# A change to a kernel

A Trainium2 kernel in Tile. Each change is traced through the code before it is run; then its result is given, and at the end why.

## The inputs

The reference program's inputs, by name, type and shape:

~~~text
x: float32 [1, 128, 256]
ctx_768: float32 [1, 12544, 192]
L0_xattn_Wq: float32 [256, 256]
L0_xattn_bq: float32 [256]
L0_xattn_Wk: float32 [192, 256]
L0_xattn_bk: float32 [256]
L0_xattn_Wv: float32 [192, 256]
L0_xattn_bv: float32 [256]
L0_xattn_W1: float32 [256, 512]
L0_xattn_b1: float32 [512]
L0_xattn_W2: float32 [512, 256]
L0_xattn_b2: float32 [256]
L0_attn_c_attn_w: float32 [256, 768]
L0_attn_c_attn_b: float32 [768]
L0_attn_c_proj_w: float32 [256, 256]
L0_attn_c_proj_b: float32 [256]
L0_ffn_Wg: float32 [256, 8]
L0_ffn_bg: float32 [8]
L0_ffn_W1: float32 [8, 256, 1024]
L0_ffn_b1: float32 [8, 1024]
L0_ffn_W2: float32 [8, 1024, 256]
L0_ffn_b2: float32 [8, 256]
L1_xattn_Wq: float32 [256, 1024]
L1_xattn_Wk: float32 [192, 1024]
L1_xattn_Wv: float32 [192, 1024]
L1_xattn_Wo: float32 [1024, 256]
L1_xattn_bo: float32 [256]
L1_attn_W: float32 [256, 256]
L1_ffn_router_kernel_DE: float32 [256, 8]
L1_ffn_kernel_gating_EDF: float32 [8, 256, 512]
L1_ffn_kernel_up_EDF: float32 [8, 256, 512]
L1_ffn_kernel_down_EFD: float32 [8, 512, 256]
~~~

## The kernel

This version passes the check below. Parts that the changes do not touch are left out, as marked.

~~~python
from contextlib import ExitStack, contextmanager
import concourse.bass as bass
import concourse.tile as tile
from concourse import mybir
from concourse.masks import make_identity
from concourse._compat import with_exitstack
F32 = mybir.dt.float32
AF = mybir.ActivationFunctionType
ALU = mybir.AluOpType
AX = mybir.AxisListType
P = 128
D = 256
C = 192
SK = 12544
NH = 16
NE = 8
KB = 512
SB = 1024
# ... lines 19 to 25 left out
def perceiver(ctx: ExitStack, tc: tile.TileContext, a: dict, out: bass.AP):
    nc = tc.nc
    const = ctx.enter_context(tc.tile_pool(name="const", bufs=1))
    ring = ctx.enter_context(tc.tile_pool(name="ring", bufs=RING))
    xp = ctx.enter_context(tc.tile_pool(name="xp", bufs=2))
    small = ctx.enter_context(tc.tile_pool(name="small", bufs=4))
    banks = {}
    @contextmanager
    def psum_pool(name, w):
        with tc.tile_pool(name=name, bufs=2, space=bass.MemoryType.PSUM) as pool:
            banks["pool"], banks["w"] = pool, w
            yield pool
    def ps_s(name):
        return banks["pool"].tile([P, 2, KB], F32, tag="s", name=name)
    def ps_w(name):
        return banks["pool"].tile([P, KB], F32, tag="w", name=name, bufs=banks["w"])
    def slot(name):
# ... lines 43 to 48 left out
    ps_wide, ps_t, ps_mm = ps_s, ps_w, ps_w
# ... lines 50 to 54 left out
    def context_weight(pool, name, ap):
        n = ap.shape[1]
        lo = pool.tile([P, n], F32, tag=name + "_lo", name=name + "_lo")
        hi = pool.tile([P, n], F32, tag=name + "_hi", name=name + "_hi")
        nc.sync.dma_start(lo, ap[0:P, :])
        nc.sync.dma_start(hi[0:64, :], ap[P:C, :])
        nc.sync.dma_start(hi[64:P, :], ap[P:C, :])
        return lo, hi
    ident = const.tile([P, P], F32, name="ident")
    make_identity(nc, ident)
    ones = const.tile([P, P], F32, name="ones")
# ... lines 66 to 94 left out
    def add_row(ps, off, n, start=False, rows=rows):
# ... lines 96 to 99 left out
    def layernorm(x, name, bank=None):
        stats = small.tile([P, nc.vector.BN_STATS_DIM], F32, tag="bnst", name=name + "_st")
        nc.vector.bn_stats(stats, x)
        mv = small.tile([P, nc.vector.BN_AGGR_DIM], F32, tag="bnmv", name=name + "_mv")
        nc.vector.bn_aggr(mv, stats)
        std = small.tile([P, 1], F32, tag="std", name=name + "_std")
        nc.scalar.activation(std, mv[:, 1:2], AF.Sqrt, bias=eps)
        if bank is None:
            table(AF.Exp, name + "_table")
        rstd = small.tile([P, 1], F32, tag="rstd", name=name + "_rstd")
        nc.vector.reciprocal(rstd, std)
        xn = xp.tile([P, D], F32, tag="xn", name=name)
        nc.vector.tensor_scalar(xn, x, mv[:, 0:1], rstd, ALU.subtract, ALU.mult)
        return xn, transposed(xp, xn, 2, name + "T", tag="xnT", bank=bank)
    def transposed(pool, t, n, name, tag, bank=None, **kw):
        tT = pool.tile([P, n, P], F32, tag=tag, name=name, **kw)
        for g in range(0, n, 4):
            m = min(4, n - g)
            pt = ps_t(f"{name}_ps{g}") if bank is None else bank
            for i in range(m):
                nc.tensor.transpose(pt[:, i * P : (i + 1) * P], t[:, (g + i) * P : (g + i + 1) * P], ident)
            nc.vector.tensor_copy(tT[:, g : g + m, :].rearrange("p c n -> p (c n)"), pt[:, : m * P])
        return tT
    def residual(x, ps, name):
        y = xp.tile([P, D], F32, tag="x", name=name)
        nc.vector.tensor_tensor(y, ps, x, ALU.add)
        return y
    def normalised(pool, acc, hd, name):
        rden = small.tile([P, NH], F32, tag="rden", name=name + "_rden")
        nc.vector.reciprocal(rden, acc[:, :, hd])
        o = pool.tile([P, NH, hd], F32, tag="o", name=name)
        nc.vector.tensor_tensor(
            o, acc[:, :, 0:hd], rden.unsqueeze(2).to_broadcast([P, NH, hd]), ALU.mult
        )
        return o.rearrange("p h d -> p (h d)")
    NS = (SK + SB - 1) // SB
    def load_context(pool, name, s, bufs, queue=None, place=None):
        k0 = s * SB
        n = min(SB, SK - k0)
        h = n // 2
        if place is None:
            lo = pool.tile([P, SB], F32, tag="ctx_lo", name=name + "_lo", bufs=bufs)
            hi = pool.tile([P, SB // 2], F32, tag="ctx_hi", name=name + "_hi", bufs=bufs)
        else:
            lo, hi = place(name + "_lo"), place(name + "_hi")
        queue = queue or nc.sync
        queue.dma_start(lo[:, :n], a["ctxT"][0:P, k0 : k0 + n])
        for r in range(2):
            queue.dma_start(
# ... lines 149 to 166 stand in the diff
        def tiled():
            for kc in range(h // P):
                ks = slice(kc * P, (kc + 1) * P)
# ... lines 170 to 185 stand in the diff
            nc.tensor.transpose(pt[:, i * P : (i + 1) * P], src[:, i, :], ident)
        return pt[:, : m * P].rearrange("p (m q) -> p m q", q=P)
    def spread_column(dst, col):
        nc.tensor.transpose(dst, col.to_broadcast([P, P]), ident)
    def evacuated(i, dst, src):
        if i:
            nc.scalar.copy(dst, src)
        else:
            nc.vector.tensor_copy(dst, src)
    def router(logits, name, then=None):
        nmax = small.tile([P, 1], F32, tag="r_nmax", name=name + "_nmax")
        nc.vector.tensor_reduce(nmax, logits, AX.X, ALU.max, negate=True)
        pr = small.tile([P, NE], F32, tag="r_e", name=name + "_e")
        nc.scalar.activation(pr, logits, AF.Exp, bias=nmax)
        tot = small.tile([P, 1], F32, tag="r_tot", name=name + "_tot")
        nc.vector.tensor_reduce(tot, pr, AX.X, ALU.add)
        rtot = small.tile([P, 1], F32, tag="r_rtot", name=name + "_rtot")
        nc.vector.reciprocal(rtot, tot)
        if then is not None:
            table(then, name + "_table")
        prob = small.tile([P, NE], F32, tag="r_p", name=name + "_p")
        nc.vector.tensor_scalar(prob, pr, rtot, None, ALU.mult)
        best = []
        for i in range(2):
            m = small.tile([P, 1], F32, tag=f"r_m{i}", name=f"{name}_m{i}")
            nc.vector.tensor_reduce(m, prob, AX.X, ALU.max)
            at = small.tile([P, NE], F32, tag=f"r_at{i}", name=f"{name}_at{i}")
            nc.vector.scalar_tensor_tensor(at, prob, m, rank, ALU.is_equal, ALU.mult)
            first = small.tile([P, 1], F32, tag=f"r_first{i}", name=f"{name}_first{i}")
            nc.vector.tensor_reduce(first, at, AX.X, ALU.max)
            oh = small.tile([P, NE], F32, tag=f"r_oh{i}", name=f"{name}_oh{i}")
            nc.vector.tensor_scalar(oh, at, first, None, ALU.is_equal)
            best.append((m, oh))
            if i == 0:
                rest = small.tile([P, NE], F32, tag="r_rest", name=name + "_rest")
                nc.vector.scalar_tensor_tensor(rest, oh, -2.0, prob, ALU.mult, ALU.add)
                prob = rest
        return best
    def combined(best, ws, scale, name):
        w = small.tile([P, NE], F32, tag="r_w", name=name + "_w")
        nc.vector.tensor_scalar(w, best[0][1], ws[0], None, ALU.mult)
        w2 = small.tile([P, NE], F32, tag="r_w2", name=name + "_w2")
        nc.vector.scalar_tensor_tensor(w2, best[1][1], ws[1], w, ALU.mult, ALU.add)
        w3 = small.tile([P, NE], F32, tag="r_w3", name=name + "_w3")
        nc.vector.tensor_scalar(w3, w2, scale, None, ALU.mult)
        return w3
    with tc.tile_pool(name="l0w", bufs=1) as lw:
        x = xp.tile([P, D], F32, tag="x", name="x0")
        nc.sync.dma_start(x, a["x"][0])
        xwk = context_weight(lw, "xwk", a["L0_xattn_Wk"])
# ... lines 236 to 238 left out
        with tc.tile_pool(name="l0x", bufs=1) as work, ExitStack() as ps0:
            pp = ps0.enter_context(psum_pool("ps0", 2))
            AHEAD, LAG = 4, 13
            NV = 5
# ... lines 243 to 245 left out
            first = [t % per_octet % 10 == 0 for t in range(len(groups))]
# ... lines 247 to 253 left out
            kTs, ps, mx, spreads, kept, os, deferred = {}, {}, {}, {}, {}, {}, {}
            vs = [work.tile([P, 8, 152], F32, name=f"x0_v{i}") for i in range(NV)]
# ... lines 256 to 263 left out
            ctxs = {}
# ... lines 265 to 284 left out
            def pieces(t):
# ... lines 286 to 292 left out
                lo, hi, h = ctxs[m]
# ... lines 294 to 297 left out
                def keys_out(r, src):
                    dst = kTs[m][:, r * h : (r + 1) * h]
# ... lines 300 to 303 left out
                def values_out(r, src):
                    n = h // P
                    dst = v[:, r * n : (r + 1) * n, 0:136].rearrange("p k (h d) -> p k h d", d=17)[:, :, :, 0:16]
                    evacuated(filling, dst, src[:, :h].rearrange("p (k h d) -> p k h d", h=8, d=16))
                def first_half(kind, make, w, evacuate):
                    bank = spare if kind == "v" and m < 2 else None
                    unit = make(f"x0_{kind}{m}", w, ctxs[m], j, bank)
                    tiled, whole, out = work_of[kind]
# ... lines 312 to 328 left out
            def scores(t):
                m, g = groups[t]
                st = [ps_s(f"x0_s{t}_{k}") for k in range(2)]
                for c in range(2):
                    ks = slice((2 * g + c) * P, (2 * g + c + 1) * P)
                    for i in range(4):
                        rs = slice(32 * i, 32 * i + 32)
# ... lines 336 to 358 left out
            def fold(b):
                spreads[b] = work.tile([P, 4, 256], F32, tag="spread", name=f"x0_spread{b}", bufs=2)
                for k in (1, 0):
                    dst, m = spreads[b][:, 2 * k : 2 * k + 2], mx[b][:, k].rearrange("p a (c n) -> p a c n", c=2)
                    if last_of[b] - start_of[b] < 9:
                        nc.vector.tensor_reduce(dst, m.rearrange("p a c n -> p a n c"), AX.X, ALU.max)
                    else:
                        nc.vector.tensor_tensor(dst, m[:, :, 0], m[:, :, 1], ALU.max)
            def range_maximum(b):
                for k in (1, 0):
                    free = last_of[b] + 1 - LAG + 2 >= start_of[b] - 1
                    pt = bank_m(f"x0_mt{b}_1") if k and free else ps_w(f"x0_mt{b}_{k}")
# ... lines 371 to 395 left out
            def shift(engine, t, k, banks, by):
                if banks.stop > banks.start:
                    v = ps[t][k].rearrange("p (a c n) -> p a c n", a=2, c=2)[:, banks]
                    n = banks.stop - banks.start
                    engine.tensor_tensor(v, v, by[:, banks].unsqueeze(2).to_broadcast([P, n, 2, 256]), ALU.add)
# ... lines 401 to 406 left out
            def exponent(t, k):
                nc.scalar.activation(ps[t][k], ps[t][k], AF.Exp)
            def attend(t):
                m, g = groups[t]
                b = range_of[t]
                if first[t]:
                    os[b] = bank_o(f"x0_o{b}")
                p = ps.pop(t)
                v = vs[m % NV]
                for c in range(2):
                    for u in range(2):
                        for i in range(4):
                            n0 = KB * (i % 2) + 256 * c + P * u
                            nc.tensor.matmul(
                                os[b][32 * i : 32 * i + 32, u * P : (u + 1) * P],
                                v[:, 2 * g + c, 17 * (2 * i + u) : 17 * (2 * i + u) + 32],
                                p[i // 2][:, n0 : n0 + P],
                                start=(first[t] and c == 0 and u == 0), stop=(last[t] and c == 1),
                                skip_group_check=True,
                            )
# ... lines 427 to 430 left out
            def gather(b, oT):
                pt = turned(ps_w(f"x0_ot{b}"), oT)
# ... lines 433 to 452 left out
            with tc.manual_schedule():
                tiled, whole, k_out = pieces(0)
# ... lines 455 to 457 left out
                _, xnT = layernorm(x, "ln0", early[:, 0])
# ... lines 459 to 462 left out
                for t in range(len(groups) + LAG + 1):
# ... lines 464 to 485 left out
                    ahead = [f for n in behind(t) for f in pieces(n)]
# ... lines 487 to 512 left out
            with tc.manual_schedule():
# ... lines 514 to 522 left out
                def load_pair(n):
                    hi = slot(f"k0_hi{n}")
                    for s in range(n, min(n + 2, NS)):
                        k0, h = s * SB, min(SB, SK - s * SB) // 2
                        lo = slot(f"k0_lo{s}")
# ... lines 528 to 534 left out
                def first_keys():
                    for s in range(NS):
                        h = pairs[s][2]
                        pk, tiled, whole = project_keys(f"k0_{s}", kw, pairs[s], 0)
# ... lines 539 to 545 left out
                steps = first_keys()
# ... lines 547 to 592 left out
                _, xnT = layernorm(x, "ln1")
# ... lines 594 to 599 left out
        with tc.tile_pool(name="l0a", bufs=1) as work, tc.manual_schedule():
# ... lines 601 to 619 left out
            pv = ps_mm("a0_pv")
# ... lines 621 to 628 left out
            for g in range(2):
                for u in range(2):
                    for i in range(4):
                        rs = slice(32 * i, 32 * i + 32)
# ... lines 633 to 635 left out
            ps = []
# ... lines 637 to 679 left out
    lw = ctx.enter_context(tc.tile_pool(name="l1w", bufs=1))
    wg = weight(lw, "wg", a["L0_ffn_Wg"])
    awT = weight(lw, "awT", a["L1_attn_WT"])
# ... lines 683 to 685 left out
    with tc.tile_pool(name="l0f", bufs=2) as work, tc.manual_schedule():
        experts[2] = expert_weights(2)
        _, xnT = layernorm(x, "ln2")
# ... lines 689 to 702 left out
        def between(e, st):
            hb = work.tile([P, 8, P], F32, tag="hb", name=f"f0_hb{e}")
            b1 = cols[:, COL_B1 + 8 * e : COL_B1 + 8 * e + 8]
            nc.vector.tensor_tensor(hb, st, b1.unsqueeze(2).to_broadcast([P, 8, P]), ALU.add)
# ... lines 707 to 709 left out
        def down(e, hT):
            w2 = experts[e][1]
            py = ps_mm(f"f0_py{e}")
            for f in range(8):
                nc.tensor.matmul(py[:, :D], hT[:, f, :], w2[f // 4][:, f % 4, :], start=(f == 0), stop=(f == 7))
# ... lines 715 to 717 left out
        den = small.tile([P, 1], F32, tag="den", name="f0_den")
        nc.vector.tensor_scalar(den, best[0][0], best[1][0], 1e-6, ALU.add, ALU.add)
        rden = small.tile([P, 1], F32, tag="rden1", name="f0_rden")
# ... lines 721 to 723 left out
        for e in range(NE):
# ... lines 725 to 729 left out
            if e == 0:
                pt = ps_t("f0_weT_ps")
                nc.tensor.transpose(pt[0:NE, 0:P], we, ident)
                weT = lw.tile([NE, P], F32, name="f0_weT")
                nc.vector.tensor_copy(weT, pt[0:NE, 0:P])
            py = down(e, hT)
            if e == 0:
                pb = ps_mm("f0_pb")
                nc.tensor.matmul(pb[:, :D], weT, b2, start=True, stop=True)
                x = residual(x, pb[:, :D], "x3_b")
            if e + 3 < NE:
                experts[e + 3] = expert_weights(e + 3)
            elif e == NE - 1:
                load_pair(10)
                load_pair(12)
            y = xp.tile([P, D], F32, tag="x", name=f"x3_{e}")
            nc.vector.scalar_tensor_tensor(y, py[:, :D], we[:, e : e + 1], x, ALU.mult, ALU.add)
            x = y
            hT = nextT
    with tc.tile_pool(name="l1x", bufs=1) as work:
        ywk = context_weight(work, "ywk", a["L1_xattn_Wk"])
        ywv = context_weight(work, "ywv", a["L1_xattn_Wv"])
        PASSES, LAG = NH // 2, NS + 1
        periods = [(j, s) for j in range(PASSES) for s in range(NS)]
        NP = len(periods)
        ctxs, kTs, vs, ps, mx, sums, spreads, os = {}, {}, {}, {}, {}, {}, {}, {}
        folded, negm, final, ywo = {}, {}, {}, []
        qT = work.tile([P, 8, P], F32, name="x1_qT")
        with tc.manual_schedule():
            ywq = [slot_weight(f"ywq{c}", a["L1_xattn_Wq"][c * P : (c + 1) * P]) for c in range(2)]
            fill(2)
            _, xnT = layernorm(x, "ln3")
            fill(1)
            def queries(j0, j1):
                pq = ps_mm(f"x1_pq{j0}")
                for j in range(j0, j1):
                    for c in range(2):
                        nc.tensor.matmul(
                            pq[:, (j - j0) * P : (j - j0 + 1) * P], ywq[c][:, 0, j * P : (j + 1) * P],
                            xnT[:, c, :], start=(c == 0), stop=(c == 1),
                        )
                nc.vector.tensor_scalar(
                    qT[:, j0:j1, :].rearrange("p j n -> p (j n)"), pq[:, : (j1 - j0) * P], 0.125, None, ALU.mult
                )
            queries(0, 1)
        oT = work.tile([P, 8, P], F32, name="x1_oT")
        def tiles_of(s):
            n = min(SB, SK - s * SB) // P
            return [(0, 4), (4, 4)] if n == 8 else [(0, n)]
# ... lines 779 to 808 stand in the diff
            for i, (c0, n) in enumerate(tiles_of(s)):
                st = ps_s(f"x1_s{t}_{i}")
                for c in range(n):
                    ks = slice((c0 + c) * P, (c0 + c + 1) * P)
                    for u in range(2):
                        rs = slice(64 * u, 64 * u + 64)
                        nc.tensor.matmul(
                            st[:, u, c * P : (c + 1) * P], kTs[t][rs, ks], qT[rs, j, :], start=True, stop=True
                        )
                sts.append(st[:, :, : n * P])
# ... lines 819 to 821 left out
        def keeping(t, sts):
            j, s = periods[t]
            ps[t] = [slot(f"x1_p{t}_{i}") for i in range(len(sts))]
            if s == 0:
                mx[j] = work.tile([P, 2, KB], F32, tag="mx", name=f"x1_mx{j}")
            def copy(i):
                nc.scalar.copy(scores_kept(ps[t][i], sts[i].shape[2] // P), sts[i])
            def maximum(i):
# ... lines 830 to 832 left out
                old = scores_kept(ps[t][0], 4) if s == 0 else mx[j][:, :, : n * P]
                nc.vector.tensor_tensor(mx[j][:, :, : n * P], sts[i], old, ALU.max)
            def first_maximum(i):
                if s or i:
                    n = sts[i].shape[2] // P
                    m = mx[j][:, :, : n * P]
                    old = scores_kept(ps[t][0], 4) if s == 0 else m
                    nc.vector.tensor_tensor(m, scores_kept(ps[t][i], n), old, ALU.max)
            return copy, maximum if j else first_maximum
        def keep(t, sts, between=None):
# ... lines 843 to 849 left out
            if between is not None:
# ... lines 851 to 855 left out
        def fold(j):
            folded[j] = work.tile([P, 2, P], F32, tag="folded", name=f"x1_folded{j}")
            nc.vector.tensor_reduce(folded[j], mx[j].rearrange("p a (c q) -> p a q c", q=P), AX.X, ALU.max)
        def pass_maximum(j):
            pt = turned(ps_w(f"x1_mt{j}"), folded[j])
            negm[j] = small.tile([P, 2], F32, tag="negm", name=f"x1_negm{j}")
            nc.vector.tensor_reduce(negm[j], pt, AX.X, ALU.max, negate=True)
        def pass_spread(j):
            spreads[j] = work.tile([P, 2, P], F32, tag="spread", name=f"x1_spread{j}", bufs=2)
            if j == PASSES - 1:
                final["sums"] = ps_s("x1_sums")
                final["both"] = ps_s("x1_both")
            pb = ps_w(f"x1_mb{j}")
            final["spread"] = pb
# ... lines 870 to 873 left out
        def once(*what):
            new = what not in done
            done.add(what)
            return new
        def shift(t, i, beside=False):
            j, s = periods[t]
            tiles = tiles_of(s)
            if i >= len(tiles) or not once("shift", t, i):
                return
            n = tiles[i][1]
            v = ps[t][i].rearrange("p (a c q) -> p a c q", a=2, q=P)[:, :, :n, :]
            engine, by = nc.gpsimd, spreads[j]
            if beside:
                engine, by = nc.vector, final["spread"][:, : 2 * P].rearrange("p (u q) -> p u q", q=P)
            engine.tensor_tensor(v, v, by.unsqueeze(2).to_broadcast([P, 2, n, P]), ALU.add)
        def shifted(t):
            j, s = periods[t]
            for i in range(2):
                shift(t, i, j == PASSES - 1 and (i == 0 or s == 0))
        def exponent(t, i):
            tiles = tiles_of(periods[t][1])
            if i < len(tiles) and once("exponent", t, i):
                v = scores_kept(ps[t][i], tiles[i][1])
                nc.scalar.activation(v, v, AF.Exp)
# ... lines 898 to 907 stand in the diff
                    for u in range(2):
                        us = slice(64 * u, 64 * u + 64)
                        n0 = KB * u + c * P
                        nc.tensor.matmul(
                            o[us, 0:P], vs[t][:, c0 + c, us], p[:, n0 : n0 + P],
                            start=(c0 + c == 0 and (s == 0 or not whole)),
                            stop=(c0 + c == total - 1 and (s == NS - 1 or not whole)), skip_group_check=True,
                        )
            return o
        def added(t, i):
# ... lines 918 to 921 left out
            p, n = ps[t][i], tiles[i][1]
            if j == PASSES - 1:
                total = final["sums"]
                if s == NS - 1:
# ... lines 926 to 929 left out
                if (s, i) == (NS - 2, len(tiles) - 1):
                    sums[j] = work.tile([P, 2, KB], F32, tag="wide", name="x1_allsums")
                nc.vector.tensor_tensor(sums.get(j, total), scores_kept(p, n), total, ALU.add)
                return
            v = p.rearrange("p (a c q) -> p a q c", a=2, q=P)[:, :, :, :n]
            part = work.tile([P, 2, P], F32, tag="part", name=f"x1_part{t}_{i}", bufs=3)
            nc.vector.tensor_reduce(part, v, AX.X, ALU.add)
# ... lines 937 to 939 left out
            total = work.tile([P, 2, P], F32, tag="sums", name=f"x1_sums{t}_{i}", bufs=3)
            nc.gpsimd.tensor_tensor(total, sums[j], part, ALU.add)
            sums[j] = total
        def attended(t, o):
# ... lines 944 to 946 left out
            if s == 0:
                os[j] = work.tile([P, P], F32, tag="o", name=f"x1_oacc{j}", bufs=2)
                nc.vector.tensor_copy(os[j], o[:, 0:P])
            else:
                nc.vector.tensor_tensor(os[j], o[:, 0:P], os[j], ALU.add)
        def pass_end(j):
            pd = ps_w(f"x1_den{j}")
            parts = [(sums[j], c) for c in range(sums[j].shape[2] // P)]
            if j == PASSES - 1:
                n = tiles_of(NS - 1)[0][1]
                parts += [(scores_kept(ps[NP - 1][0], n), c) for c in range(n)]
            for i, (part, c) in enumerate(parts):
                for u in range(2):
                    nc.tensor.matmul(
                        pd[64 * u : 64 * u + 64, 0:P], ones[:, 0:64], part[:, u, c * P : (c + 1) * P],
                        start=(i == 0), stop=(i == len(parts) - 1), skip_group_check=True,
                    )
            if j < PASSES - 1:
                nc.vector.reciprocal(pd[:, 0:P], pd[:, 0:P])
                nc.vector.tensor_tensor(oT[:, j, :], os[j], pd[:, 0:P], ALU.mult)
            else:
                os[j] = work.tile([P, P], F32, tag="o", name=f"x1_rden{j}", bufs=2)
                nc.vector.reciprocal(os[j], pd[:, 0:P])
        def projected(j0, j1):
            for j in range(j0, j1):
                nc.tensor.matmul(
                    final["both"][:, 1, :D], oT[:, j, :], ywo[j // 4][:, j % 4, :], start=(j == 0), stop=False
                )
        through = []
        queue = []
        def two_periods(t):
            at = periods[t][1]
            ends, ends_later, begins = at == NS - 1, at == NS - 2, at == 0
            b = [t - LAG, t + 1 - LAG]
            nx = [u + 2 for u in b]
            j = periods[t][0] - begins
            def taken(u, o):
                attended(u, o)
                if periods[u][1] == NS - 1:
                    through.append(periods[u][0])
            def summed(n, *new):
                queue.extend((u, i) for u in new for i in range(len(tiles_of(periods[u][1]))))
# ... lines 989 to 994 stand in the diff
            for u, o in os_:
# ... lines 996 to 1001 stand in the diff
                for u in nx[: 1 if ends_later else 2]:
                    shifted(u)
# ... lines 1004 to 1011 stand in the diff
                if begins:
                    maximum(1)
                    copy(1)
# ... lines 1015 to 1053 stand in the diff
                else:
                    maximum(0)
# ... lines 1056 to 1087 stand in the diff
            copy(0)
            if begins or ends:
                exponents(nx[1])
            if begins:
                summed(0, nx[1])
            if len(sts) == 2:
# ... lines 1094 to 1101 stand in the diff
        with tc.manual_schedule():
            for t in range(NP + LAG):
                if t in PAIRED:
                    if (t - PAIRED[0]) % 2 == 0:
                        two_periods(t)
                    continue
                before, live = t - LAG, t < NP
                e = before + 1
                end = live and periods[t][1] == NS - 1
                if before == NP - 1:
                    pass_end(PASSES - 1)
                o = attend(before) if 0 <= before else None
                if 0 < t <= NP and periods[t - 1][1] == NS - 1:
                    pass_spread(periods[t - 1][0])
                if t == NP + 1:
                    context(t)
                    ywo.extend(
# ... lines 1119 to 1128 stand in the diff
                k = keys(t + 1) if NS <= t + 1 < NP else None
                if t < NS:
# ... lines 1131 to 1140 stand in the diff
                    shifted(e + 1)
                late = 0 <= e < NP and periods[e][1] < 2
                if 0 <= e < NP and not late:
                    exponents(e)
                    if e == NP - 1:
                        table(AF.Sqrt, "ln4_table0")
                if o is not None:
                    added(before, 0)
                    if not end:
                        added(before, 1)
# ... lines 1151 to 1163 stand in the diff
                    fill(2 if t < 4 else 1)
                if t in (5, 7):
                    queries(*((1, 5) if t == 5 else (5, 8)))
                if end:
                    fold(periods[t][0])
# ... lines 1169 to 1185 stand in the diff
                    if end:
# ... lines 1187 to 1196 stand in the diff
            projected(PASSES - 1, PASSES)
# ... lines 1198 to 1204 stand in the diff
        for c in range(2):
            nc.tensor.matmul(ps[:, :P], xnT[:, c, :], xnT[:, c, :], start=(c == 0), stop=(c == 1))
        nmax = small.tile([P, 1], F32, tag="s_nmax", name="a1_nmax")
        nc.vector.tensor_reduce(nmax, ps[:, :P], AX.X, ALU.max, negate=True)
        nb = small.tile([P, 1], F32, tag="s_nb", name="a1_nb")
        nc.vector.tensor_scalar(nb, nmax, 1.0 / 16.0, None, ALU.mult)
        ex = work.tile([P, P], F32, name="a1_e")
        nc.scalar.activation(ex, ps[:, :P], AF.Exp, bias=nb, scale=1.0 / 16.0)
        table(AF.Sqrt, "ln5_table0")
        tot = small.tile([P, 1], F32, tag="s_tot", name="a1_tot")
        nc.vector.tensor_reduce(tot, ex, AX.X, ALU.add)
        rtot = small.tile([P, 1], F32, tag="s_rtot", name="a1_rtot")
# ... lines 1217 to 1245 stand in the diff
        for c in range(2):
            nc.tensor.matmul(pl[:, :NE], xnT[:, c, :], wr[:, c, :], start=(c == 0), stop=(c == 1))
        gu = [
            [slot_weight(f"f1_{k}{e}", a[f"L1_ffn_kernel_{k}_EDF"][e]) for k in ("gating", "up")]
            + [slot_weight(f"f1_wd{e}", a["L1_ffn_kernel_down_EFD"][e])]
            for e in range(NE)
        ]
        def up(e, st, i):
            for f in range(4):
                fs = slice(f * P, (f + 1) * P)
                for c in range(2):
# ... lines 1257 to 1263 left out
        def fused(e, st, act):
            fuse = work.tile([P, 4, P], F32, tag="fuse", name=f"f1_fuse{e}")
            nc.vector.tensor_tensor(fuse.rearrange("p f n -> p (f n)"), st[:, 1, :], act, ALU.mult)
# ... lines 1267 to 1271 left out
        dif = small.tile([P, 1], F32, tag="dif", name="f1_dif")
        nc.vector.tensor_tensor(dif, best[1][0], best[0][0], ALU.subtract)
        e2 = small.tile([P, 1], F32, tag="e2", name="f1_e2")
        nc.scalar.activation(e2, dif, AF.Exp)
        table(AF.Silu, "f1_table")
        den = small.tile([P, 1], F32, tag="den", name="f1_den")
        nc.vector.tensor_scalar(den, e2, 1.0, None, ALU.add)
        rden = small.tile([P, 1], F32, tag="rden1", name="f1_rden")
# ... lines 1280 to 1282 left out
        for e in range(NE):
# ... lines 1284 to 1288 left out
            py = ps_mm(f"f1_py{e}")
            for f in range(4):
                nc.tensor.matmul(py[:, :D], fuse[:, f, :], gu[e][2][:, f, :], start=(f == 0), stop=(f == 3))
            y = xp.tile([P, D], F32, tag="x", name=f"x6_{e}")
            nc.vector.scalar_tensor_tensor(y, py[:, :D], we[:, e : e + 1], x, ALU.mult, ALU.add)
# ... lines 1294 to 1338 left out
~~~

## The check

Each version is built for the chip and then run in the instruction-level simulator with its race detector on. The run must end, and the outputs must be finite and agree with the reference within bounds. A version can fail by a data race, a semaphore race, a deadlock, NaN or inf, wrong values, a read of memory that it has not written, or a refusal by the build. The simulator fills memory that was never written with NaN and refuses most reads of bytes that still belong to an earlier tile. Tile gives a tile its slot at its first write; tiles of one tag take their slots in the order in which the code first writes them, while other ready work may be reordered; a deadlock over slots is found when the kernel is built. The race detector takes semaphore waits and drains, with what follows from them, as order. Queue order serves between TensorE's matmuls and transposes, except in the row-tile case below; on another engine it does not order a compute instruction's write after an earlier compute instruction's read, whatever the distance. It also counts as data races, when nothing orders them, two engines on one PSUM bank and 32-partition quadrant, reads included; two matmuls from different row tiles of one tiling mode into one bank and quadrant; and two Pool instructions in which different Q7 cores both read or both write the same 16 partitions, the cores being counted from each operand's start partition. A wait on an engine's compute instruction covers its earlier compute instructions. Most reads of SBUF or PSUM bytes last written under another tensor's name are refused, padding included.

## Change 1, to the kernel above

~~~diff
--- before.py
+++ after.py
@@ -149,18 +149,18 @@
                 hi[64 * r : 64 * r + 64, :h], a["ctxT"][P:C, k0 + r * h : k0 + (r + 1) * h]
             )
         return lo, hi, h
-    def project_keys(name, wk, cx, j, bank=None, ahead=True):
+    def project_keys(name, wk, cx, j, bank=None):
         lo, hi, h = cx
         ps = [(bank or ps_w)(f"{name}_{r}") for r in range(2)]
         js = slice(j * P, (j + 1) * P)
         def tiled():
             for r in range(2):
                 rs = slice(64 * r, 64 * r + 64)
-                nc.tensor.matmul(ps[r][:, :h], wk[1][rs, js], hi[rs, :h], start=ahead, stop=not ahead)
+                nc.tensor.matmul(ps[r][:, :h], wk[1][rs, js], hi[rs, :h], start=True, stop=False)
         def whole(r):
-            nc.tensor.matmul(ps[r][:, :h], wk[0][:, js], lo[:, r * h : (r + 1) * h], start=not ahead, stop=ahead)
+            nc.tensor.matmul(ps[r][:, :h], wk[0][:, js], lo[:, r * h : (r + 1) * h], start=False, stop=True)
         return ps, tiled, whole
-    def project_values(name, wv, cx, j, bank=None, ahead=True):
+    def project_values(name, wv, cx, j, bank=None):
         lo, hi, h = cx
         ps = [(bank or ps_w)(f"{name}_{r}") for r in range(2)]
         js = slice(j * P, (j + 1) * P)
@@ -170,16 +170,44 @@
                 for r in range(2):
                     rs = slice(64 * r, 64 * r + 64)
                     nc.tensor.matmul(
-                        ps[r][:, ks], hi[rs, ks], wv[1][rs, js], start=(ahead and kc == 0), stop=not ahead,
+                        ps[r][:, ks], hi[rs, ks], wv[1][rs, js], start=(kc == 0), stop=False,
                         skip_group_check=True,
                     )
         def whole(r):
             for kc in range(h // P):
                 nc.tensor.matmul(
                     ps[r][:, kc * P : (kc + 1) * P], lo[:, r * h + kc * P : r * h + (kc + 1) * P],
-                    wv[0][:, js], start=(not ahead and kc == 0), stop=ahead, skip_group_check=True,
+                    wv[0][:, js], start=False, stop=True, skip_group_check=True,
                 )
         return ps, tiled, whole
+    def in_row_tiles(name, w, cx, matmul):
+        lo, hi, h = cx
+        ps = [ps_w(f"{name}_{r}") for r in range(2)]
+        def step(i):
+            for kc in matmul(h):
+                for u in range(2):
+                    us = slice(64 * u, 64 * u + 64)
+                    r = 1 - u if i == 1 else u
+                    src = hi[us] if i == 2 else lo[us, r * h : (r + 1) * h]
+                    args = ps[r], w[i == 2][us], src, kc
+                    yield args, i == 0 and kc == 0, i == 2
+        return ps, step
+    def project_keys_in_rows(name, wk, cx, j):
+        h = cx[2]
+        js = slice(j * P, (j + 1) * P)
+        ps, step = in_row_tiles(name, wk, cx, lambda h: [0])
+        def go(i):
+            for (dst, w, src, _), start, stop in step(i):
+                nc.tensor.matmul(dst[:, :h], w[:, js], src[:, :h], start=start, stop=stop)
+        return ps, go
+    def project_values_in_rows(name, wv, cx, j):
+        js = slice(j * P, (j + 1) * P)
+        ps, step = in_row_tiles(name, wv, cx, lambda h: range(h // P))
+        def go(i):
+            for (dst, w, src, kc), start, stop in step(i):
+                ks = slice(kc * P, (kc + 1) * P)
+                nc.tensor.matmul(dst[:, ks], src[:, ks], w[:, js], start=start, stop=stop, skip_group_check=True)
+        return ps, go
     def turned(pt, src):
         m = src.shape[1]
         for i in range(m):
@@ -779,30 +807,30 @@
         def context(t):
             place = slot if t >= NP and (t - NP) % 3 == 2 else None
             ctxs[t] = load_context(work, f"x1_ctx{t}", (t + 1) % NS, 2, place=place)
-        def keys(t, ahead=True):
+        def keys(t):
             j, s = periods[t]
             kTs[t] = work.tile([P, SB], F32, tag="kT", name=f"x1_kT{t}", bufs=2)
             cx = ctxs[t - 1]
             h = cx[2]
-            pk, tiled, whole = project_keys(f"x1_k{t}", ywk, cx, j, ahead=ahead)
+            pk, go = project_keys_in_rows(f"x1_k{t}", ywk, cx, j)
             def out(r):
                 dst = kTs[t][:, r * h : (r + 1) * h]
                 if r:
                     nc.scalar.copy(dst, pk[r][:, :h])
                 else:
                     nc.vector.tensor_copy(dst, pk[r][:, :h])
-            return tiled, whole, out
-        def values(t, ahead=True):
+            return go, out
+        def values(t):
             j, s = periods[t]
             vs[t] = work.tile([P, 8, P], F32, tag="v", name=f"x1_v{t}", bufs=3)
             cx = ctxs[t + LAG - 2]
             n = cx[2] // P
-            pv, tiled, whole = project_values(f"x1_v{t}", ywv, cx, j, ahead=ahead)
+            pv, go = project_values_in_rows(f"x1_v{t}", ywv, cx, j)
             def out(r):
                 nc.scalar.copy(
                     vs[t][:, r * n : (r + 1) * n, :].rearrange("p k d -> p (k d)"), pv[r][:, : n * P]
                 )
-            return tiled, whole, out
+            return go, out
         def scores(t):
             j, s = periods[t]
             sts = []
@@ -898,10 +926,10 @@
         def exponents(t):
             for i in range(2):
                 exponent(t, i)
-        def attend(t, bank=None):
+        def attend(t):
             j, s = periods[t]
             whole = j == PASSES - 1
-            o = final["both"][:, 0] if whole else ps_w(f"x1_o{t}") if bank is None else bank
+            o = final["both"][:, 0] if whole else ps_w(f"x1_o{t}")
             total = sum(n for c0, n in tiles_of(s))
             for p, (c0, n) in zip(ps[t], tiles_of(s)):
                 for c in range(n):
@@ -989,6 +1017,12 @@
                 while queue and n:
                     added(*queue.pop(0))
                     n -= 1
+            def whole(f, *steps):
+                for i in steps or range(3):
+                    f[0](i)
+            def out(f):
+                for r in range(2):
+                    f[1](r)
             os_ = [(u, attend(u)) for u in b[: 1 if begins else 2] if u >= 0]
             over = list(through)
             through.clear()
@@ -996,6 +1030,8 @@
                 taken(u, o)
             for i in over:
                 pass_end(i)
+            if begins:
+                fold(j)
             context(t)
             context(t + 1)
             if not ends and not begins:
@@ -1004,8 +1040,7 @@
             kTs[t] = kTs.get(t) or firstk[t]
             sts = scores(t)
             k, v = keys(t + 1), values(t + 1 - NS)
-            k[0]()
-            v[0]()
+            whole(k)
             copy, maximum = keeping(t, sts)
             copy(0)
             if begins or ends:
@@ -1015,39 +1050,28 @@
                 else:
                     maximum(0)
                     fold(j)
-                for f in k[1:]:
-                    for r in range(2):
-                        f(r)
+                out(k)
                 pass_maximum(j)
-                v[1](0)
+                whole(v, 0)
                 pass_spread(j)
-                v[1](1)
-                for r in range(2):
-                    v[2](r)
-                first, second = (b[1], nx) if begins else (nx[0], nx[1:])
-                shift(first, 0, True)
-                shift(first, 1)
-                for u in second:
-                    shifted(u)
-                exponents(first)
-                if begins:
-                    summed(2, first)
-                    exponents(nx[0])
-                    summed(1, nx[0])
-                else:
-                    summed(3, first)
+                whole(v, 1, 2)
+                out(v)
+                first = [(u, i) for u in (b[1:] + nx if begins else nx) for i in range(2)]
+                for i in (0, 2):
+                    shift(*first[i], True)
+                for u, i in first:
+                    shift(u, i)
+                for u, i in first[:2]:
+                    exponent(u, i)
             else:
-                for f in (k, v):
-                    for r in range(2):
-                        f[1](r)
+                whole(v)
                 if ends_later:
-                    k[2](1)
-                    for r in range(2):
-                        v[2](r)
+                    k[1](1)
+                    out(v)
                 maximum(1)
                 copy(1)
                 if ends_later:
-                    k[2](0)
+                    k[1](0)
                     maximum(0)
                     exponents(nx[0])
                     summed(3, nx[0])
@@ -1056,32 +1080,32 @@
                     if len(queue) > 1:
                         summed(1)
                     exponent(nx[0], 0)
-                    for r in range(2):
-                        k[2](r)
+                    out(k)
                     exponent(nx[0], 1)
-                    for r in range(2):
-                        v[2](r)
+                    out(v)
                     exponents(nx[1])
                     summed(3, *nx)
-            k, v = keys(t + 2, False), values(t + 2 - NS, False)
-            for f in (k, v):
-                for r in range(2):
-                    f[1](r)
+            k, v = keys(t + 2), values(t + 2 - NS)
+            whole(k)
+            if ends:
+                summed(2, nx[0])
+                exponent(nx[1], 0)
+                out(k)
+                summed(1, nx[1])
+            elif begins:
+                summed(2, b[1])
+                exponent(nx[0], 0)
+                out(k)
+                exponent(nx[0], 1)
+                summed(1, nx[0])
+            else:
+                out(k)
+            whole(v)
             if begins:
-                late = attend(b[1], ps_s(f"x1_o{b[1]}")[:, 0])
-            k[0]()
-            v[0]()
-            if ends:
-                exponent(nx[1], 0)
-            for r in range(2):
-                k[2](r)
-            for r in range(2):
-                v[2](r)
-            if begins:
-                taken(b[1], late)
-            if ends:
-                summed(1, nx[1])
-            else:
+                o = attend(b[1])
+                taken(b[1], o)
+            out(v)
+            if not begins and not ends and at != NS - 3:
                 summed(1)
             sts = scores(t + 1)
             copy, maximum = keeping(t + 1, sts)
@@ -1094,8 +1118,6 @@
                 maximum(1)
                 copy(1)
             maximum(0)
-            if ends_later:
-                fold(j)
             for u in b:
                 ps.pop(u, None)
         PAIRED = range(NS - 1, NP - 2)
@@ -1119,10 +1141,6 @@
                         slot_weight(f"ywo{i}", a["L1_xattn_Wo"][512 * i : 512 * i + 512]) for i in range(2)
                     )
                 if t == NP + 3:
-                    for c in range(2):
-                        nc.tensor.matmul(
-                            final["both"][:, 1, D : 2 * D], ones, awT[:, c, :], start=(c == 0), stop=(c == 1)
-                        )
                     projected(0, PASSES - 1)
                 if t != NP + 1 and (NS <= t + 1 < NP or 0 <= e + 1 < NP):
                     context(t)
@@ -1131,10 +1149,6 @@
                     kTs[t] = firstk[t]
                 v = values(e + 1) if 0 <= e + 1 < NP else None
                 sts = scores(t) if live else None
-                if v:
-                    if k:
-                        k[0]()
-                    v[0]()
                 if 0 <= e < NP and periods[e][1] == 0:
                     shifted(e)
                 if 0 <= e + 1 < NP and periods[e + 1][1]:
@@ -1151,13 +1165,15 @@
                     attended(before, o)
                 short = k and v and periods[t + 1][1] == NS - 1
                 def evicted():
-                    k[2](1)
+                    k[1](1)
                     for r in range(2):
-                        v[2](r)
+                        v[1](r)
+                def whole(f):
+                    for i in range(3):
+                        f[0](i)
                 if short:
-                    for f in (k, v):
-                        for r in range(2):
-                            f[1](r)
+                    whole(k)
+                    whole(v)
                 if live:
                     keep(t, sts, evicted if short else None)
                 if t < NS:
@@ -1169,17 +1185,16 @@
                 if late:
                     exponents(e)
                 if short:
-                    k[2](0)
+                    k[1](0)
                 elif k and v:
+                    whole(k)
                     for r in range(2):
                         k[1](r)
-                    for r in range(2):
-                        k[2](r)
                 final_v = v and t == NP - 1
                 if final_v:
-                    for f in v[1:]:
-                        for r in range(2):
-                            f(r)
+                    whole(v)
+                    for r in range(2):
+                        v[1](r)
                 if end:
                     pass_maximum(periods[t][0])
                 if o is not None:
@@ -1187,10 +1202,9 @@
                         added(before, 1)
                     del ps[before]
                 if v and not short and not final_v:
+                    whole(v)
                     for r in range(2):
                         v[1](r)
-                    for r in range(2):
-                        v[2](r)
                 if 0 < before and periods[before - 1][1] == NS - 1:
                     pass_end(periods[before - 1][0])
             nc.vector.tensor_tensor(oT[:, PASSES - 1, :], final["both"][:, 0, 0:P], os[PASSES - 1], ALU.mult)
@@ -1198,7 +1212,9 @@
             py = final["both"][:, 1]
             add_row(py[:, :D], ROW_BO, D)
             x = residual(x, py[:, :D], "x4")
-            wsum = final["both"][:, 1, D : 2 * D]
+            pc = ps_mm("a1_pc")
+            for c in range(2):
+                nc.tensor.matmul(pc[:, :D], ones, awT[:, c, :], start=(c == 0), stop=(c == 1))
     with tc.tile_pool(name="l1a", bufs=1) as work, tc.manual_schedule():
         xn, xnT = layernorm(x, "ln4")
         ps = ps_mm("a1_ps")
@@ -1217,29 +1233,30 @@
         nc.vector.reciprocal(rtot, tot)
         pr = work.tile([P, P], F32, name="a1_p")
         nc.vector.tensor_scalar(pr, ex, rtot, None, ALU.mult)
-        vac = work.tile([P, P], F32, name="a1_vac")
-        nc.vector.scalar_tensor_tensor(vac, pr, 0.01, pr, ALU.is_lt, ALU.mult)
-        vs = small.tile([P, 1], F32, tag="s_vs", name="a1_vs")
-        nc.vector.tensor_reduce(vs, vac, AX.X, ALU.add)
         sp = work.tile([P, P], F32, name="a1_sp")
-        nc.vector.tensor_tensor(sp, pr, vac, ALU.subtract)
+        nc.vector.scalar_tensor_tensor(sp, pr, 0.01, pr, ALU.is_ge, ALU.mult)
+        pt = ps_t("a1_spT_ps")
+        nc.tensor.transpose(pt[:, 0:P], sp, ident)
         ss = small.tile([P, 1], F32, tag="s_ss", name="a1_ss")
         nc.vector.tensor_reduce(ss, sp, AX.X, ALU.add)
         ss1 = small.tile([P, 1], F32, tag="s_ss1", name="a1_ss1")
         nc.vector.tensor_scalar(ss1, ss, 1e-9, None, ALU.add)
         rs = small.tile([P, 1], F32, tag="s_rs", name="a1_rs")
         nc.vector.reciprocal(rs, ss1)
-        spn = work.tile([P, P], F32, name="a1_spn")
-        nc.vector.tensor_scalar(spn, sp, rs, None, ALU.mult)
-        spT = transposed(work, spn, 1, "a1_spT", tag="spT")
+        spT = work.tile([P, P], F32, name="a1_spT")
+        nc.vector.tensor_copy(spT, pt[:, 0:P])
         pa = ps_mm("a1_pa")
-        nc.tensor.matmul(pa[:, :D], spT[:, 0, :], xn, start=True, stop=True)
-        x = residual(x, pa[:, :D], "x5a")
+        nc.tensor.matmul(pa[:, :D], spT, xn, start=True, stop=True)
+        vac = work.tile([P, P], F32, name="a1_vac")
+        nc.gpsimd.tensor_tensor(vac, pr, sp, ALU.subtract)
+        vs = small.tile([P, 1], F32, tag="s_vs", name="a1_vs")
+        nc.vector.tensor_reduce(vs, vac, AX.X, ALU.add)
         vs1 = small.tile([P, 1], F32, tag="s_vs1", name="a1_vs1")
         nc.vector.tensor_scalar(vs1, vs, 0.01, None, ALU.mult)
-        y = xp.tile([P, D], F32, tag="x", name="x5")
-        nc.vector.scalar_tensor_tensor(y, wsum, vs1, x, ALU.mult, ALU.add)
-        x = y
+        y = xp.tile([P, D], F32, tag="x", name="x5a")
+        nc.vector.scalar_tensor_tensor(y, pc[:, :D], vs1, x, ALU.mult, ALU.add)
+        x = xp.tile([P, D], F32, tag="x", name="x5")
+        nc.vector.scalar_tensor_tensor(x, pa[:, :D], rs, y, ALU.mult, ALU.add)
     with tc.tile_pool(name="l1f", bufs=2) as work, tc.manual_schedule():
         _, xnT = layernorm(x, "ln5")
         pl = ps_mm("f1_pl")
~~~

### Trace

1. Hunks in order.
- `project_keys`, `project_values`: `ahead` is dropped and the flags are fixed at the old `ahead=True` values.
- New `in_row_tiles`, `project_keys_in_rows`, `project_values_in_rows`: three steps of K=64 matmuls into two tiles of PSUM tag "w".
- `keys`, `values` of layer 1: use the new functions and return `go, out`.
- `attend`: loses `bank`, so it always takes tag "w" or `final["both"][:, 0]`.
- `two_periods`: gains `whole` and `out`; `fold(j)` moves to `begins`; shifts, exponents and `summed` counts are reordered.
- Single-period loop: the early `k[0]()`, `v[0]()` are removed; `whole(k)`, `whole(v)` come later.
- `wsum` in `final["both"]` is replaced by `pc = ps_mm("a1_pc")`, tag "w".
- Block `l1a`: `sp` by `is_ge`, transpose before normalising, `vac` on GpSimd, `pc` read late.

2. Layer 0 callers. The printed call `project_keys(f"k0_{s}", kw, pairs[s], 0)` passes no `ahead`, and `make(..., j, bank)` has five arguments. The new flags equal the default ones, so these instructions are unchanged.

3. Arithmetic of `in_row_tiles`, with h = 512 and `r = 1 - u if i == 1 else u`.
- i=0: u=0 gives `lo[0:64, 0:512]` into ps[0], start. u=1 gives `lo[64:128, 512:1024]` into ps[1], start.
- i=1: u=0 gives `lo[0:64, 512:1024]` into ps[1]. u=1 gives `lo[64:128, 0:512]` into ps[0].
- i=2: u=0 gives `hi[0:64]` into ps[0]. u=1 gives `hi[64:128]` into ps[1]. The weight is `w[True]`, the `hi` weight tile, which `context_weight` fills in both halves.

ps[0] therefore gets channels 0..63, 64..127 and 128..191 of half 0, and ps[1] gets the same for half 1. The contraction is complete. Stationary and moving operands start on the same partition `64 * u`.

4. Accumulation bits for the values. `start` is `i == 0 and kc == 0`. The Trainium skill, page "PSUM — Partial Sum Buffer", states that a first matmul clears the bits of the whole bank on the quadrants it writes. Here M = 128, so all four quadrants are cleared. At i=0, kc = 1..3 overwrite their own columns, and steps 1 and 2 then add. For s = 12: 12544 − 12288 = 256, so h = 128 and only kc = 0 runs. The numbers would be right if the order held.

5. Is that order one the check accepts? The old `tiled` kept row tile r on bank ps[r] alone, and `whole` ran with K = 128, which is another tiling mode. The new code in `whole(k)` issues, back to back on TensorE:
- #1: rows 0..63 into ps[0]
- #2: rows 64..127 into ps[1]
- #3 (i=1, u=0): rows 0..63 into ps[1]
- #4 (i=1, u=1): rows 64..127 into ps[0]
- #5 (i=2, u=0): rows 0..63 into ps[0]
- #6 (i=2, u=1): rows 64..127 into ps[1]

All six have K = 64, one tiling mode. Each output `dst[:, :h]` spans 128 partitions, so every quadrant of its bank. #2 and #3 are neighbours from different row tiles into the bank of ps[1]. #4 and #5 are such neighbours on the bank of ps[0]. #1 and #4 form a further pair.

The same PSUM page says that different row tiles may not access one bank together and that software must synchronise them. It also records a collision error at four or more fp32 columns; here there are 512, or 128.

6. Does anything order #2 before #3? Two TensorE instructions get queue order only, and the check does not count queue order across row tiles. A wait on TensorE would have to cover #2. The instruction #3 reads `lo[0:64, 512:1024]` and `ywk[0][0:64, js]`, both written by DMA. Any wait it carries is on a DMA semaphore, and those DMAs do not follow #2, which reads the same tiles. `go(i)` contains only `nc.tensor.matmul`, and `whole` is `for i in range(3): f[0](i)` with nothing between the steps. No drain is written. The pair is unordered, on every schedule.

7. Where it is first met. NS = 13, LAG = 14, NP = 104 and `PAIRED = range(12, 102)`.
- For t < 12, `k` needs `13 <= t + 1` and is None. `v` needs `e + 1 = t - 12 >= 0` and is None too.
- t = 12 enters `two_periods(12)` with at = 12, so `ends` holds. It calls `keys(13), values(0)`, then `whole(k)` directly after `scores(12)`. The pair of step 5 is issued there.
- In the values, step 0 ends with (kc=3, u=1) into ps[1], and step 1 begins with (kc=0, u=0) into ps[1]. The columns differ, but the bank and quadrants are the same.
- The split `whole(v, 0)`, `pass_spread(j)`, `whole(v, 1, 2)` may put a wait before step 1. Steps 1 and 2 stay adjacent with the same kind of crossing: the last matmul of step 1 has rows 64..127 into ps[0], and the first of step 2 has rows 0..63 into ps[0].

8. Slots of tag "w", since a build deadlock would come before the run. The depth `banks["w"]` for layer 1 is set in lines left out. In the passing code `k[0]()` and `v[0]()` wrote four "w" tiles before any eviction, and tag "s" holds 2 × 2 banks of the 8. That gives w = 4.
- `ends` branch: pk0 and pk1 are written and `out(k)` evicts them. Then come `pt`, pv0, pv1 and `pb`. `pb` stays live for `shift(*first[i], True)`, which is issued before the second `keys`. At most four tiles are open, and each reader precedes the fifth write.
- `begins`, second half: `out(k)`, `whole(v)`, then `attend(b[1])` as a third tile, read by `taken` at once.

No cycle shows in these printed lines. The `ring` slot timing depends on `RING` and on parts of `added` that are left out.

9. `pc`. It is written at the end of `l1x` and read in `l1a`. After it come the `ln4` transpose tile, `a1_ps` and `a1_spT_ps`, which makes four tiles. `a1_pa` is the fifth and can take the slot of the `ln4` tile, freed by its `tensor_copy`. Whether the PSUM pool spans both blocks is left out. The old `wsum` was read across the same boundary from that pool.

10. `l1a` operands.
- `vac = pr - sp` on GpSimd has three SBUF tiles, all starting at partition 0, so each core stays on its own partitions.
- Each `scalar_tensor_tensor` has one PSUM input, `pc[:, :D]` or `pa[:, :D]`.
- `pa` has queries on its partitions, so `rs` scales the right rows: x5 = x4 + pc·vs1 + pa·rs, as before.

11. `fold(j)` under `begins`. With at = 0, `j = periods[t][0] - 1`, and the last maximum of that pass was issued in the previous pair, where at = 11 and t+1 has s = 12. It precedes `keeping(t, sts)`, which makes the new "mx" tile, so the old `mx[j]` is read before the new tile needs its slot.

12. Forecast. Steps 5 to 7 show adjacent matmuls from row tiles 0..63 and 64..127 of one tiling mode writing one PSUM bank with only queue order between them. This holds on every schedule and is first reached at t = 12. A build deadlock over slots would rank earlier, but step 8 finds none in the printed lines. A miscount in `summed` could show later, as wrong values. The version is expected to fail by a data race, a PSUM bank conflict on ps[1] inside `whole(k)`.

Verdict before the run: it fails with a data race (chance of passing: 10 in 100).

### Result

The version failed with a data race.

~~~text
PsumBankConflict: PSUM bank conflict (core 0): PE WRITE(x1_k13_1_6180) and the earlier PE WRITE(x1_k13_1_6180) both use PSUM bank 2, partitions 0-31, and nothing orders them: the earlier instruction is PE instruction #3583 and engine PE is only synchronized with PE instructions through #3569. PSUM collision: two Tensor Engine matmuls from different row tiles (stationary operands at SBUF partitions 64 and 0, tiling mode 64x128) write the same PSUM bank quadrant (partitions 0-127 and 0-127) without ordering. The PE array runs different row tiles of one tiling mode concurrently; on trn2 this is NRT error 1004 (PSUM_COLLISION) at 4 or more fp32 columns per matmul and silently wrong sums at 1-2 columns.
Prior Instruction I-6185 :  PE Matmult wait:S[DVE_49]>=548 out=[dt.float32@x1_k13_1_6180_set:[[512, 128], [1, 512]]] in=[dt.float32@x1_ctx12_lo_6163_set+66048:[[1024, 64], [1, 512]], dt.float32@ywk_lo_5775_set+65664:[[1024, 64], [1, 128]]] start_tensor_calc=True stop_tensor_calc=False tile_size=(64, 128) tile_position=(64, 0) 
Current Instruction I-6186 :  PE Matmult out=[dt.float32@x1_k13_1_6180_set:[[512, 128], [1, 512]]] in=[dt.float32@x1_ctx12_lo_6163_set+512:[[1024, 64], [1, 512]], dt.float32@ywk_lo_5775_set+128:[[1024, 64], [1, 128]]] start_tensor_calc=False stop_tensor_calc=False tile_size=(64, 128) tile_position=(0, 0) 
~~~

## Trying a fix

Step 5 found it: prior I-6185 (tile_position 64, PE #3583) is its #2 and current I-6186 (tile_position 0) its #3, both on `x1_k13_1`, bank 2; PE is synchronised only through #3569. Channels of `lo` need full-height matmuls; only `hi` suits row tiles with separate banks.

~~~diff
--- before.py
+++ after.py
@@ -186,10 +186,9 @@
         def step(i):
             for kc in matmul(h):
-                for u in range(2):
-                    us = slice(64 * u, 64 * u + 64)
-                    r = 1 - u if i == 1 else u
-                    src = hi[us] if i == 2 else lo[us, r * h : (r + 1) * h]
-                    args = ps[r], w[i == 2][us], src, kc
-                    yield args, i == 0 and kc == 0, i == 2
+                for r in (0, 1) if i == 0 else (i - 1,):
+                    rs = slice(64 * r, 64 * r + 64)
+                    src = lo[:, r * h : (r + 1) * h] if i else hi[rs]
+                    args = ps[r], w[0] if i else w[1][rs], src, kc
+                    yield args, i == 0 and kc == 0, i > 0
         return ps, step
     def project_keys_in_rows(name, wk, cx, j):
~~~

Step 0 now puts `hi` rows 0..63 only into ps[0] and rows 64..127 only into ps[1]; steps 1 and 2 add `lo` with K = 128, another tiling mode, for keys and values alike. Both banks still get their first write and `start` in step 0, so slot order and callers stay. The remaining risk is a hidden second fault: the moved `summed` calls, tag "w" slots, or `pc` in `l1a`. Counting the queue shows none. Chance of passing: 82 in 100.

The patched version passed the check.

The run confirms that `hi` in row tiles with one bank each, followed by `lo` at K = 128, closes the conflict for keys and values; the patched version was not run on a chip. The patch cures the fault. It gives up the split of `lo`: both new functions now issue the matmuls of `project_keys` and `project_values`. In the cause, "need full-height matmuls" is too strong: the change's K = 64 halves would also be ordered with a wait on the earlier matmuls before step 1 and another before step 2, since #4 and #5 cross on `ps[0]` as #2 and #3 do on `ps[1]`.

## Why change 1 failed

The rule that decides the case is in the check and on the Trainium skill's page "PSUM — Partial Sum Buffer": matmuls from different row tiles of one tiling mode may not write one bank and quadrant without synchronisation, and queue order does not supply it.

The original `tiled` kept rows `64 * r` on `ps[r]` alone, and `whole` used another tiling mode.

A chip would be harmed (not run): that page records error 1004 for matmuls as wide as these.

The trace in hindsight. Step 5 decided the case, and step 7 placed it rightly at `whole(k)` for `keys(13)`. Step 8 inferred w = 4 for a depth that is set in left-out lines, and step 9 rested on that depth and on the unprinted span of the PSUM pool. The patched version passed, so those doubts are settled for the simulator, though the depth itself stays unprinted. Step 10 is wrong in saying that each `scalar_tensor_tensor` has one PSUM input: the one that writes `sp` reads `pr` twice and nothing from PSUM, which changes nothing in the outcome. The crossing in the values (step 7) was not reached by the failing run; the patched `in_row_tiles` removes it too. The patch leaves the `summed` counts, `fold(j)`, `pc` and `l1a` as the change wrote them, and the pass closes those doubts for the simulator, though no run tested these hunks alone. The count of the queue named in the try is not shown, and `added` is partly left out, so that point rests on the pass.

To carry over. When matmuls run in row tiles, whether or not they accumulate, list the row tile and the bank of each matmul in issue order, and check that no bank quadrant is written from two row tiles of one tiling mode unless a wait or a drain, or what follows from one, orders the later matmul after the earlier.
